# A change to a kernel

A Trainium2 kernel in raw Bass. Each change is traced through the code before it is run; then its result is given, and at the end why.

## The inputs

The reference program's inputs, by name, type and shape:

~~~text
x: float32 [32, 64, 256]
ctx_512: float32 [32, 64, 64]
L0_attn_conv_w: float32 [256, 1, 4]
L0_attn_conv_b: float32 [256]
L0_attn_x_proj_w: float32 [160, 256]
L0_attn_dt_proj_w: float32 [256, 128]
L0_attn_dt_proj_b: float32 [256]
L0_attn_A_log: float32 [256, 16]
L0_attn_D_param: float32 [256]
L0_xattn_Wq: float32 [2048, 256]
L0_xattn_w_kc_q: float32 [16, 128, 192]
L0_xattn_w_kc_kv: float32 [16, 128, 64]
L0_xattn_W_qr: float32 [16, 192, 64]
L0_xattn_W_kr: float32 [16, 64, 64]
L0_xattn_Wo: float32 [256, 2048]
L0_ffn_gate_w: float32 [8, 256]
L0_ffn_w1: float32 [8, 256, 176]
L0_ffn_w2: float32 [8, 176, 256]
L0_ffn_w3: float32 [8, 256, 176]
L0_ffn_sw1: float32 [256, 176]
L0_ffn_sw2: float32 [176, 256]
L0_ffn_sw3: float32 [256, 176]
~~~

## The kernel

This version passes the check below. Parts that the changes do not touch are left out, as marked.

~~~python
import numpy as np
import concourse.bass as bass
import concourse.mybir as mybir
from contextlib import ExitStack
P = 128
D = 256
KD = D // P
T_ALL, SEQ = 2048, 64
GT = 512
NG = T_ALL // GT
TT = GT // P
NB = GT // SEQ
NBP = NB // 2
NS, RANK, TAPS = 16, 128, 4
H, DC, DQ, R = 16, 64, 192, 64
HP = H // 2
QT = 2 * DQ // P
# ... lines 18 to 23 stand in the diff
UNITS = [0, 0, 0, 0, 1, 2, 2, 2, 1, 0, 1, 1, 1, 1, 0, 1, 1, 0, 1, 1, 0, 0]
TAIL_AT = (3, 6)
FRONT = [[], ["split", "abs"], ["log1p"], ["series"], ["dt"], [], [], []]
LOG_AT = 2
X3_EARLY = 1
assert len(UNITS) == HP + 1 + MT and sum(UNITS) == NS
def pool_adds(g):
    return FIRST_ADDS if isinstance(g, int) and g == 0 else POOL_ADDS
def states(step, ahead):
# ... lines 33 to 38 left out
    return 3 * TT // LN_PARTS[k] + 6
CONV_N = KD * TAPS
SPLITS = HP + MT
SP_M, SP_DT, SP_N = 1, 12, 13
SMALL = 1 / 64
SPLIT_N = 4
UNIT_N = 4
TAIL_YT, TAIL_X1, TAIL_N = 2, 4, 4
KV_N = 5
# ... lines 48 to 53 stand in the diff
POOL_ADDS = (1, 2)
DOWN_LAG = 7
GATE_N = 29
FFN_N = 2
def before(g, per, s, depth):
    return g * per + max(0, s + 1 - depth)
CREDIT = {"sync": {"out_done": 16},
# ... lines 61 to 67 stand in the diff
    def at(self, name, n):
        return self[name], n + CREDIT_OF.get(name, 0)
class Steps:
    def __init__(self, eng, s, name, per):
        self.eng, self.s, self.name, self.per, self.k, self.base = eng, s, name, per, 0, 0
    def start(self, round_):
        assert self.k in (0, self.per), (self.k, self.per)
        self.base, self.k = round_ * self.per, 0
        return self
# ... lines 77 to 79 left out
    def at(self, k):
        return self.s.at(self.name, self.base + k)
# ... lines 82 to 84 left out
def build(nc, a, out):
# ... lines 86 to 88 left out
    with ctx:
        def sb(name, shape, dt=f32):
            return ctx.enter_context(nc.sbuf_tensor(name, shape, dt))
        def sem(name):
            return ctx.enter_context(nc.semaphore(name))
        ident = sb("ident", [P, P])
        sel_bc = sb("sel_bc", [96, 2 * NS, P], bf16)
        sel_comb = sb("sel_comb", [96, MT, P], bf16)
        rope_q = sb("rope_q", [P, 2, QT, SEQ])
        rope_k = sb("rope_k", [P, 2, DC])
        conv_w = sb("conv_w", [P, KD, TAPS])
        vecs = sb("vecs", [P, 3, KD])
        conv_b, dt_b, d_par = vecs[:, 0, :], vecs[:, 1, :], vecs[:, 2, :]
        a_neg = sb("a_neg", [P, KD, NS])
        xp_dt = sb("xp_dt", [P, KD, RANK])
        xp_bc = sb("xp_bc", [P, KD, 96])
        dtw = sb("dtw", [RANK, D])
        gate_w = sb("gate_w", [P, KD, E])
# ... lines 107 to 118 stand in the diff
        ln_stats = [sb(f"ln_stats{k}", [P, TT, 6]) for k in range(3)]
        ln_mv = [sb(f"ln_mv{k}", [P, TT, 2]) for k in range(3)]
        ln_s = [sb(f"ln_s{k}", [P, 3, TT]) for k in range(3)]
        conv_in = sb("conv_in", [P, KD, NB, SEQ + TAPS - 1])
        xc = sb("xc", [P, KD, GT])
        dt_ = sb("dt", [P, KD, GT])
        u = sb("u", [P, KD, GT])
        da = sb("da", [P, 2, KD, GT])
# ... lines 127 to 149 left out
        at = [0]
# ... lines 151 to 157 left out
        wq_in = part(H * D, 0).rearrange("p (h d) -> p h d", h=H)
        wkq_in = part(H * DQ).rearrange("p (h d) -> p h d", h=H)
        wo_in = part(H * D, 0).rearrange("p (h d) -> p h d", h=H)
        wkv_in = part(H * DC).rearrange("p (h d) -> p h d", h=H)
        wkr_in = part(H * DC).rearrange("p (h d) -> p h d", h=H)
        wqr_in = part(H * DQ).rearrange("p (h d) -> p h d", h=H)
        prod = part(QT * 2 * GT, 0).rearrange("p (t c n) -> p t c n", t=QT, c=2)
# ... lines 165 to 179 left out
        comb_t = sb("comb_t", [96, GT], bf16)
        bank = [ctx.enter_context(nc.psum_tensor(f"bank{i}", [P, GT], f32)) for i in range(8)]
        dtc_ps, bc_ps = bank[0], bank[1]
        q_ps, r2, r3 = [bank[3], bank[4], bank[5]], bank[6], bank[7]
        x3_ps = [bank[5], bank[6]]
        w2_ps = [bank[2], bank[6]]
        x1_ps = tail_ps = [bank[0], bank[1]]
        z_ps = [bank[2], bank[0]]
# ... lines 188 to 210 stand in the diff
        def _(sp):
            for name, c in CREDIT["sync"].items():
                sp.sem_inc(s[name], c)
            def load(name, dst, src):
                sp.dma_start(dst, src).then_inc(s[name], 16)
            def load_x(g):
                sp.wait_ge(*s.at("tail", g * TAIL_N))
                load("ld_x", x_raw[:, :, :], a["x"][bass.ds(g * GT, GT), :].rearrange("(n p) d -> p n d", p=P))
            def load_ctx(g):
                sp.wait_ge(*s.at("kv", g * KV_N))
                src = a["ctx"][bass.ds(g * GT, GT), :].rearrange("(b l) d -> l b d", l=SEQ)
                for dup in range(2):
                    load("ld_c", kr[dup * SEQ:(dup + 1) * SEQ, :, :], src)
# ... lines 224 to 238 stand in the diff
            load("ld_mix", vecs[:, :, :], a["vecs"])
            load("ld_mix", a_neg[:, :, :], a["a_log"])
            load("ld_mix", xp_dt[:, :, :], a["xp_dt"])
            load("ld_mix", xp_bc[:, :, :], a["xp_bc"])
            load("ld_mix", dtw[:, :], a["dtw"])
            load("ld_mix", sel_bc[:, :, :], a["sel_bc"])
            load("ld_const", rope_k[:, :, :], a["rope_k"])
            load("ld_const", rope_q[:, :, :, :], a["rope_q"])
            load("ld_const", sel_comb[:, :, :], a["sel_comb"])
            load("ld_const", gate_w[:, :, :], a["gate_w"])
            load("ld_const", prio[:, :], a["prio"])
# ... lines 250 to 255 stand in the diff
            load("ld_prep2", wkv_in, a["wkv"])
# ... lines 257 to 276 stand in the diff
        def _(pool):
            for name, c in CREDIT["gpsimd"].items():
                pool.sem_inc(s[name], c)
            for k, (t, val) in enumerate([
                    (conv_in[:, :, :, 0:TAPS - 1], 0.0),
                    (minus_half[:, :], -0.5),
                    (bd[0:SEQ, :, SEQ:], 0.0), (bd[SEQ:, :, 0:SEQ], 0.0),
                    (da[:, :, :, 0:GT:SEQ], 0.0),
# ... lines 285 to 297 left out
            kv = Steps(pool, s, "kv", KV_N)
            def rope_keys(g):
                kv.start(g)
# ... lines 301 to 303 left out
                for lo in (0, DC // 2):
                    hi = DC // 2 - lo
                    kv.mark(nc.gpsimd.tensor_tensor(
                        kr_t[:, :, lo:lo + DC // 2], kr[:, :, hi:hi + DC // 2],
                        rope_k[:, 1:2, lo:lo + DC // 2].to_broadcast([P, NB, DC // 2]), ALU.mult))
                pool.wait_ge(*kv.at(2))
                kv.link(nc.gpsimd.tensor_tensor(kr[:, :, :], kr[:, :, :], cos, ALU.mult))
                for rows, cols in ((slice(0, SEQ), slice(0, DC)), (slice(SEQ, P), slice(DC, P))):
                    kv.link(nc.gpsimd.tensor_tensor(bd[rows, :, cols], kr[rows], kr_t[rows], ALU.add))
            def unit(g, n):
                last = n - ADD_LAG
                if last in pool_adds(g):
                    pool.wait_ge(*s.at("pool_hc", g * NS + last + 1))
# ... lines 317 to 324 left out
                nc.gpsimd.tensor_tensor(h[:, n % SLOTS] if n else y[:, :, :], h[:, n % SLOTS], c,
                                        ALU.mult).then_inc(s["pool_hc"], 1)
            def norm(g, p):
                n = g * HP + p
                pool.wait_ge(*s.at("softmax", n * SM_N + SM_N))
                pool.wait_ge(*s.at("pe_at", n))
                inv = sm_s[:, 2, :].unsqueeze(2).to_broadcast([P, NB, SEQ])
                nc.gpsimd.tensor_tensor(sh, ex, inv, ALU.mult).then_inc(s["pool_at"], 1)
            def ffn_tile(g, m):
                n = g * MT + m
                pool.wait_ge(*s.at("ffn", (n + 1) * FFN_N))
                pool.wait_ge(*s.at("act_g", n + 1))
# ... lines 337 to 358 stand in the diff
                for n in states(HP, ahead):
                    unit(g + 1, n)
# ... lines 361 to 375 stand in the diff
                body(i, True, True)
            body(NG - 2, True, False)
            body(NG - 1, False, False)
        @block.scalar
        def _(act):
            for name, c in CREDIT["scalar"].items():
                act.sem_inc(s[name], c)
            def evict(dst, src, name):
                nc.scalar.activation(dst, src, ACT.Copy).then_inc(s[name], 1)
            act.wait_ge(*s.at("ld_mix", 7 * 16))
            nc.scalar.activation(a_neg[:, :, :], a_neg[:, :, :], ACT.Exp).then_inc(s["a_ready"], 1)
            def front_conv_in(g):
                act.wait_ge(*s.at("pe_x1t", g + 1))
                for k in range(KD):
                    evict(conv_in[:, k, :, TAPS - 1:], x1_ps[k][:, :].rearrange("p (b t) -> p b t", b=NB),
# ... lines 391 to 394 left out
            def front_proj(g):
                act.wait_ge(*s.at("pe_proj", 2 * g + 1))
                evict(dt_raw, dtc_ps[:, :], "act_dt_raw")
                act.wait_ge(*s.at("pe_proj", 2 * g + 2))
                evict(bc_hi, bc_ps[0:96, :], "act_bc_hi")
                evict(bc_parts[0:32, :], bc_ps[0:32, :], "act_bc_part")
# ... lines 401 to 410 left out
            def decay(g, n):
                act.wait_ge(*s.at("unit", before(g, NS, n, 2) * UNIT_N))
                act.wait_ge(*s.at("softplus", g * SP_N + SP_DT))
                for k in range(KD):
                    dst = da[:, n % 2, k, :].rearrange("p (b t) -> p b t", b=NB)[:, :, 1:]
                    src = dt_[:, k, :].rearrange("p (b t) -> p b t", b=NB)[:, :, 1:]
                    nc.scalar.activation(dst, src, ACT.Exp, scale=a_neg[:, k, n:n + 1]).then_inc(s["act_da"], 1)
            def take_b(g, n):
                act.wait_ge(*s.at("pe_b", g * NS + n + 1))
                act.wait_ge(*s.at("unit", before(g, NS, n, 2) * UNIT_N))
                evict(b_sb[:, n % 2, :], bc_ps[:, :], "act_b")
            def take_c(g, n):
                act.wait_ge(*s.at("pe_c", g * NS + n + 1))
                act.wait_ge(*s.at("pool_hc", before(g, NS, n, 2)))
                evict(c_sb[:, n % 2, :], dtc_ps[:, :], "act_c")
            def fetch(g, n):
# ... lines 427 to 445 stand in the diff
                for k in range(KD):
                    evict(x_hi[:, k, :], tail_ps[k][:, :], "act_hq")
            def keys(g):
                act.wait_ge(*s.at("pe_kv", g + 1))
                act.wait_ge(*s.at("pe_sc", g * HP))
                for k, b in enumerate((q_ps[1], r3)):
                    evict(kb[:, 4 * k:4 * k + 4, :], b[:, :].rearrange("p (b c) -> p b c", c=P), "act_kb")
            def pair_qp(g, p):
# ... lines 454 to 456 left out
                evict(qp, r2[:, :], "act_qp")
            def pair_at(g, p):
# ... lines 459 to 461 left out
                evict(at_t, r3[:, :].rearrange("p (b s) -> p b s", b=NBP), "act_at")
            def pair_exp(g, p):
                n = g * HP + p
                act.wait_ge(*s.at("softmax", n * SM_N + SM_MAX))
                act.wait_ge(*s.at("pool_at", n))
# ... lines 467 to 470 left out
            def pair_ctx(g, p):
                n = g * HP + p
                act.wait_ge(*s.at("pe_ctx", n + 1))
                if p == 0:
                    act.wait_ge(*s.at("pe_w2", g * MT))
                evict(ctx_t[:, p, :], r3[:, :], "act_ctx")
            def ffn_tile(g, m):
                n = g * MT + m
                act.wait_ge(*s.at("pe_hu", n + 1))
                act.wait_ge(*s.at("pool_act", before(g, MT, m, 2)))
                nc.scalar.activation(th_f[:, m % 2, :], hu_ps(2 * m)[:, :], ACT.Tanh,
                                     scale=0.5).then_inc(s["act_tf"], 1)
            def ffn_gate(g, m):
                n = g * MT + m
# ... lines 485 to 490 stand in the diff
            front_conv_in(0)
            front_tanh(0)
# ... lines 493 to 502 stand in the diff
                    src = bank[3 + 2 * c + p % 2][:, 0:4 * DC].rearrange("p (b d) -> p b d", b=4)
                    evict(n_mat[:, p, c, 0:4:3, :], src[:, 0:4:3, :], "prep2_out")
                    for b, rows in ((1, slice(0, SEQ)), (2, slice(SEQ, P))):
                        evict(n_mat[rows, p, c, b, :], src[rows, b, :], "prep2_out")
                act.wait_ge(*s.at("pe_prep3", p + 1))
                evict(u_mat[:, p, :], bank[7][:, 0:D], "prep3_out")
            act.wait_ge(*s.at("ld_const", 80))
            evict(gate_hi[:, :, :], gate_w[:, :, :], "gate_split")
# ... lines 511 to 524 stand in the diff
                if ahead:
                    front_conv_in(g + 1)
                for p in range(HP):
                    now = states(p, ahead)
                    pair_qp(g, p)
                    if ahead and p == 0:
                        front_tanh(g + 1)
                    if ahead and p == 1:
                        front_z(g + 1)
                    for n in now[:1]:
                        take_b(g + 1, n)
                    if p:
                        pair_at(g, p - 1)
                    for n in now[:1]:
                        take_c(g + 1, n)
# ... lines 540 to 546 stand in the diff
                        take_b(g + 1, n)
                    if p:
                        pair_ctx(g, p - 1)
                    for n in now[1:]:
                        take_c(g + 1, n)
                        decay(g + 1, n)
                    if ahead and p == 0:
                        front_proj(g + 1)
                pair_at(g, HP - 1)
# ... lines 556 to 558 left out
                for j in range(2):
                    act.wait_ge(*s.at("pe_x3t", 2 * g + j + 1))
                    evict(x_hi[:, :, j * GT // 2:(j + 1) * GT // 2],
                          x3_ps[j][:, :].rearrange("p (k n) -> p k n", k=KD), "act_x3t")
                act.wait_ge(*s.at("pe_logit", g + 1))
                nc.scalar.activation(gt[0][:, :, :], r3[:, 0:TT * E].rearrange("p (t e) -> p t e", e=E),
                                     ACT.Exp, scale=-1.0).then_inc(s["act_ge"], 1)
                for m in range(MT):
                    now = states(HP + 1 + m, ahead)
                    if m == 1:
                        act.wait_ge(*s.at("pe_comb", g + 1))
                        evict(comb_t[:, :], r3[0:96, :], "act_comb")
                        ffn_gate(g, 0)
# ... lines 572 to 579 stand in the diff
                        take_c(g + 1, n)
# ... lines 581 to 588 stand in the diff
                body(i, True)
            body(NG - 1, False)
        @block.vector
        def _(dve):
            for name, c in CREDIT["vector"].items():
                dve.sem_inc(s[name], c)
            V = nc.vector
            ln = [Steps(dve, s, LN_SEM[k][0], ln_out(k)) for k in range(3)]
            def layernorm(k, g, x, xn, part_=0, meanwhile=None):
# ... lines 598 to 617 left out
                for t in tiles:
                    step.mark(V.tensor_scalar(xn[:, t, :], x[:, t, :], mv[:, t, 0:1], w[:, 1, t:t + 1],
                                              ALU.subtract, ALU.mult))
# ... lines 621 to 642 left out
            split = Steps(dve, s, "bc_split", SPLIT_N)
            soft = Steps(dve, s, "softplus", SP_N)
            def front_split(g):
                split.start(g)
                dve.wait_ge(*s.at("act_bc_hi", g + 1))
                dve.wait_ge(*s.at("act_bc_part", g + 1))
                split.link(V.tensor_tensor(bc_r, bc_ps[0:96, :], bc_hi, ALU.subtract))
                split.mark(V.tensor_copy(bc_parts[32:64, :], bc_r[32:64, :]))
                split.link(V.tensor_copy(bc_hi[64:96], bc_r[64:96, :]))
                split.mark(V.tensor_tensor(bc_parts[64:96, :], bc_r[64:96, :], bc_hi[64:96], ALU.subtract))
# ... lines 653 to 657 left out
            def front_log1p(g):
                dve.wait_ge(*s.at("act_e", g + 1))
                soft.link(V.tensor_scalar(sp_c, sp_e[:, :, :], 1.0, -1.0, ALU.add, ALU.add))
                soft.link(V.tensor_tensor(sp_c, sp_e[:, :, :], sp_c, ALU.subtract))
# ... lines 662 to 682 left out
            def add_y(g, n):
                if n > 0 and n not in pool_adds(g):
                    dve.wait_ge(*s.at("pool_hc", g * NS + n + 1))
                    dve.wait_ge(*s.at("y_add", g * (NS - 1) + n - 1))
                    V.tensor_tensor(y[:, :, :], y[:, :, :], h[:, n % SLOTS], ALU.add).then_inc(s["y_add"], 1)
            def unit(g, n):
# ... lines 689 to 700 left out
                if n == SLOTS:
                    dve.wait_ge(*s.at("pool_hc", g * NS + 1))
# ... lines 703 to 721 left out
            def hq_lo(g):
                dve.wait_ge(*s.at("act_hq", (g + 1) * KD))
                for k in range(KD):
                    V.tensor_tensor(x_lo[:, k, :], tail_ps[k][:, :], x_hi[:, k, :].bitcast(f32),
                                    ALU.subtract).then_inc(s["hq_lo"], 1)
            def x3_lo(g, j):
                dve.wait_ge(*s.at("act_x3t", 2 * g + j + 1))
                cols = slice(j * GT // 2, (j + 1) * GT // 2)
                V.tensor_tensor(x_lo[:, :, cols], x3_ps[j][:, :].rearrange("p (k n) -> p k n", k=KD),
                                x_hi[:, :, cols].bitcast(f32), ALU.subtract).then_inc(s["x3_lo"], 1)
            def products(g, p):
                n = g * HP + p
                if p == 0:
                    dve.wait_ge(*s.at("pe_w2", g * MT))
                dve.wait_ge(*s.at("pe_qp", n))
                for t in range(QT):
                    dve.wait_ge(*s.at("pe_qb", n * QT + t + 1))
# ... lines 739 to 750 left out
            def softmax_inv(g, p):
                n = g * HP + p
                dve.wait_ge(*s.at("act_ex", (n + 1) * NB))
                dve.wait_ge(*s.at("pool_at", n))
                sm.mark(V.reciprocal(sm_s[:, 2, :], sm_s[:, 1, :]))
            f = Steps(dve, s, "ffn", FFN_N)
# ... lines 757 to 764 left out
            def route(g):
                gate.start(g)
                tiny = lambda k: g_s[:, k, :]
                wide = lambda k: g_s[:, k, :].unsqueeze(2).to_broadcast([P, TT, E])
# ... lines 769 to 774 left out
                for k, hot in ((0, gt[3]), (1, gt[4])):
                    step(V.tensor_reduce(tiny(k), left[:, :, :], axis=AX.X, op=ALU.max))
                    step(tt(hot[:, :, :], left[:, :, :], wide(k), ALU.is_equal))
                    step(tt(hot[:, :, :], hot[:, :, :], pr, ALU.mult))
                    step(V.tensor_reduce(tiny(2), hot[:, :, :], axis=AX.X, op=ALU.max))
                    step(tt(hot[:, :, :], hot[:, :, :], wide(2), ALU.is_equal))
# ... lines 781 to 787 left out
                for k in range(2):
                    step(tt(tiny(5 + k), tiny(k), tiny(4), ALU.mult))
                    step(V.tensor_scalar(tiny(5 + k), tiny(5 + k), 1.25, None, ALU.mult))
                    step(tt(gt[3 + k][:, :, :], gt[3 + k][:, :, :], wide(5 + k), ALU.mult))
                step(tt(gt[6][:, :, :], gt[3][:, :, :], gt[4][:, :, :], ALU.add))
                step(V.tensor_copy(g_bf[:, 0], gt[6][:, :, :]))
                step(tt(gt[1][:, :, :], gt[6][:, :, :], g_bf[:, 0], ALU.subtract))
# ... lines 795 to 799 left out
            def route_parts(g):
                gate.mark(V.tensor_copy(comb[:, :, 32:32 + E], g_bf[:, 1]))
                gate.mark(V.tensor_tensor(comb[:, :, 64:64 + E], gt[1][:, :, :], g_bf[:, 1], ALU.subtract))
# ... lines 803 to 817 left out
            dve.wait_ge(*s.at("gate_split", 1))
            V.tensor_tensor(gate_lo[:, :, :], gate_w[:, :, :], gate_hi[:, :, :].bitcast(f32),
                            ALU.subtract).then_inc(s["gate_split"], 1)
            tail(0)
            front_ln(1, lambda: hq_lo(0))
            front = {"split": front_split, "abs": front_abs, "log1p": front_log1p,
                     "series": front_series, "dt": front_dt}
            def body(g, ahead, further):
# ... lines 826 to 840 left out
                for j in range(2):
# ... lines 842 to 846 left out
                    layernorm(2, g, x2, xn3, j, (lambda: x3_lo(g, 0)) if j else None)
                for n in states(HP, ahead):
                    unit(g + 1, n)
                x3_lo(g, 1)
# ... lines 851 to 858 left out
                if ahead:
                    tail(g + 1)
                    if further:
                        front_ln(g + 2, lambda: hq_lo(g + 1))
                    else:
                        hq_lo(g + 1)
                dve.wait_ge(*s.at("pe_w2", (g + 1) * MT))
# ... lines 866 to 868 left out
            with dve.Fori(0, NG - 2) as i:
                body(i, True, True)
            body(NG - 2, True, False)
            body(NG - 1, False, False)
        @block.tensor
        def _(pe):
            for name, c in CREDIT["tensor"].items():
                pe.sem_inc(s[name], c)
            mm = nc.tensor.matmul
            def group(b, pairs, name=None):
                for i_, (l, r) in enumerate(pairs):
                    last = mm(b, l, r, start=i_ == 0, stop=i_ == len(pairs) - 1)
                if name:
                    last.then_inc(s[name], 1)
            def passes(hi, lo, k, cols=slice(0, GT)):
                return [(hi, x_hi[:, k, cols]), (hi, x_lo[:, k, cols]), (lo, x_hi[:, k, cols])]
            def to_channels(xn, banks, name, tiles=range(TT)):
                for k in range(KD):
                    for t in tiles:
                        last = nc.tensor.transpose(banks[k][:, t * P:(t + 1) * P], xn[:, t, k * P:(k + 1) * P],
                                                   ident[:, :])
                last.then_inc(s[name], 1)
            def front_x1t(g, wait_lo):
                pe.wait_ge(*s.at("ln1", (g + 1) * ln_out(0)))
                pe.wait_ge(*s.at("act_hq", g * KD))
                if wait_lo:
                    pe.wait_ge(*s.at("hq_lo", g * KD))
# ... lines 896 to 916 left out
            def tail_yt(g):
                pe.wait_ge(*s.at("tail", g * TAIL_N + TAIL_YT))
                for t in range(TT):
                    for k in range(KD):
                        at_ = (t % 2) * D + k * P
                        last = nc.tensor.transpose(tail_ps[t // 2][:, at_:at_ + P], yt[:, k, t * P:(t + 1) * P],
                                                   ident[:, :])
# ... lines 924 to 927 left out
            def keys(g):
                pe.wait_ge(*s.at("kv", (g + 1) * KV_N))
                pe.wait_ge(*s.at("ffn", g * MT * FFN_N))
                pe.wait_ge(*s.at("act_g", g * MT))
                for b in range(NB):
                    last = nc.tensor.transpose((q_ps[1], r3)[b // 4][:, (b % 4) * P:(b % 4 + 1) * P], bd[:, b, :],
                                               ident[:, :])
                last.then_inc(s["pe_kv"], 1)
            def query(g, p):
# ... lines 937 to 944 stand in the diff
                    if p:
                        pe.wait_ge(*s.at("prod_done", (n - 1) * PROD_N + 2 * t + 2))
                    c = slice(t * P, (t + 1) * P)
                    group(q_ps[t][:, :], [pair for k in range(KD) for pair in passes(hi[:, k, c], lo[:, k, c], k)],
                          "pe_qb")
            def latent_query(g, p):
                n = g * HP + p
                pe.wait_ge(*s.at("prod_done", (n + 1) * PROD_N))
# ... lines 953 to 957 left out
                for i_, (t, c) in enumerate(todo):
                    for hd in range(2):
                        blk, tile = (t, t) if hd == 0 else (2 + t, 1 + t)
                        last = mm(r2[hd * DC:(hd + 1) * DC, :], n_mat[:, p, c, blk, :], prod[:, tile, c, :],
                                  start=i_ == 0, stop=i_ == len(todo) - 1)
                last.then_inc(s["pe_qp"], 1)
            def scores(g, p):
# ... lines 965 to 968 left out
                for bp in range(NBP):
                    for o in range(2):
                        b = 2 * bp + o
                        last = mm(r2[o * SEQ:(o + 1) * SEQ, bp * P:(bp + 1) * P], qp[:, b * SEQ:(b + 1) * SEQ],
                                  kb[:, b, :], start=bp == 0, stop=bp == NBP - 1, skip_group_check=True)
                last.then_inc(s["pe_sc"], 1)
            def weights_t(g, p):
                n = g * HP + p
                pe.wait_ge(*s.at("pool_at", n + 1))
# ... lines 978 to 980 left out
                for bp in range(NBP):
                    last = nc.tensor.transpose(r3[:, bp * P:(bp + 1) * P], w[:, bp, :], ident[:, :])
                last.then_inc(s["pe_at"], 1)
            def context(g, p):
                n = g * HP + p
                pe.wait_ge(*s.at("act_at", n + 1))
                for b in range(NB):
                    last = mm(r3[:, b * SEQ:(b + 1) * SEQ], bd[:, b, :],
                              at_t[:, b // 2, (b % 2) * SEQ:(b % 2 + 1) * SEQ],
                              start=b == 0, stop=b == NB - 1, skip_group_check=True)
                last.then_inc(s["pe_ctx"], 1)
            def project(g, p, j):
                pe.wait_ge(*s.at("act_ctx", g * HP + p + 1))
                if p == 0:
                    pe.wait_ge(*s.at("prod_done", (g + 1) * HP * PROD_N))
                for t in (2 * j, 2 * j + 1):
                    last = mm(q_ps[j][:, (t % 2) * D:(t % 2 + 1) * D], ctx_t[:, p, t * P:(t + 1) * P],
                              u_mat[:, p, :], start=p == 0 and t % 2 == 0, stop=p == HP - 1,
                              skip_group_check=True)
                if p == HP - 1:
# ... lines 1001 to 1008 stand in the diff
                cols = slice(j * GT // 2, (j + 1) * GT // 2)
                pairs = [pair for k in range(KD) for pair in passes(hi[:, w, k, :], lo[:, w, k, :], k, cols)]
                for i_, (l, x) in enumerate(pairs):
                    last = mm(hu_ps(use)[:, cols], l, x, start=(j, i_) == (0, 0),
                              stop=(j, i_) == (1, len(pairs) - 1), skip_group_check=True)
                if w and j:
# ... lines 1015 to 1022 stand in the diff
                        pe.wait_ge(*s.at("act_z", (g + 2) * KD))
                else:
                    last_m, last_w = divmod(use - (5 if use < 8 else 3), 2)
                    pe.wait_ge(*s.at("ffn", (g * MT + last_m) * FFN_N + last_w + 1))
                group(hu_ps(use)[:, :], [pair for k in range(KD) for pair in passes(hi[:, w, k, :], lo[:, w, k, :], k)],
                      "pe_hu" if w else None)
            def x3_rows(g, j):
                pe.wait_ge(*s.at("ln3", (g * 2 + j + 1) * ln_out(2)))
                for k in range(KD):
                    for t in range(2):
                        at_ = (2 * k + t) * P
                        last = nc.tensor.transpose(x3_ps[j][:, at_:at_ + P], xn3[:, 2 * j + t, k * P:(k + 1) * P],
                                                   ident[:, :])
                last.then_inc(s["pe_x3t"], 1)
            def logits(g, j):
                pe.wait_ge(*s.at("x3_lo", 2 * g + j + 1))
                pe.wait_ge(*s.at("act_ctx", (g + 1) * HP))
                for t in (2 * j, 2 * j + 1):
                    pairs = [pair for k in range(KD)
                             for pair in passes(gate_hi[:, k, :], gate_lo[:, k, :], k, slice(t * P, (t + 1) * P))]
                    for i_, (w, x) in enumerate(pairs):
                        last = mm(r3[:, t * E:(t + 1) * E], x, w, start=(t, i_) == (0, 0),
                                  stop=(t, i_) == (TT - 1, len(pairs) - 1), skip_group_check=True)
                if j:
                    last.then_inc(s["pe_logit"], 1)
            def ffn_gate(g, m):
                n = g * MT + m
                if m:
                    pe.wait_ge(*s.at("act_g", n))
# ... lines 1052 to 1054 left out
            def ffn_down(g, m, ahead):
                n = g * MT + m
                pe.wait_ge(*s.at("pool_act", n + 1))
                slot = m % RING2
                pe.wait_ge(*s.at(f"ld_w2_{slot}", (g * len(range(slot, MT, RING2)) + m // RING2 + 1) * 16))
                if m == 0:
                    pe.wait_ge(*s.at("ffn", (g * MT + 2) * FFN_N + 1))
                for t in range(TT):
                    last = mm(w2_ps[t // 2][:, (t % 2) * D:(t % 2 + 1) * D], act_h[:, m, t * P:(t + 1) * P],
                              w2[:, slot, :], start=m == 0 and t % 2 == 0, stop=m == MT - 1, skip_group_check=True)
                last.then_inc(s["pe_w2"], 1)
            pe.wait_ge(*s.at("ld_ident", 16))
            front_x1t(0, False)
            pe.wait_ge(*s.at("ld_const", 80))
            pe.wait_ge(*s.at("ld_mix", 7 * 16))
            front_proj(0)
# ... lines 1071 to 1083 stand in the diff
                    rows = slice(c * R, (c + 1) * R)
                    wqr = wqr_in[rows, 2 * p:2 * p + 2, :].rearrange("p h q -> p (h q)")
                    for blk, (tile, hd) in enumerate(((0, 0), (1, 0), (1, 1), (2, 1))):
                        last = mm(bank[3 + 2 * c + p % 2][:, blk * DC:(blk + 1) * DC],
                                  wqr[:, tile * P:(tile + 1) * P], wkr_in[rows, 2 * p + hd, :],
                                  start=blk == 0, stop=blk == 3, skip_group_check=True)
                last.then_inc(s["pe_prep2"], 1)
                if p >= 1:
                    pe.wait_ge(*s.at("prep3_out", p))
                for hd in range(2):
                    last = mm(bank[7][hd * DC:(hd + 1) * DC, 0:D], wkv_in[:, 2 * p + hd, :],
                              wo_in[:, 2 * p + hd, :], start=True, stop=True)
                last.then_inc(s["pe_prep3"], 1)
# ... lines 1097 to 1105 stand in the diff
                    fold_pair(n - NS // 2)
                if n + 1 < NS:
                    send_b(0, n + 1)
                    send_c(0, n + 1)
            tail_yt(0)
            tail_x2t(0)
            pe.wait_ge(*s.at("gate_split", 2))
            pe.wait_ge(*s.at("prep2_out", HP * 6))
            pe.wait_ge(*s.at("prep3_out", HP))
            keys(0)
            def body(g, ahead):
# ... lines 1117 to 1163 left out
                for m in range(MT):
# ... lines 1165 to 1167 left out
                    if m == 1:
                        ffn_up(g, 1, 1, ahead)
                        pe.wait_ge(*s.at("gate", (g + 1) * GATE_N))
                        for t in range(TT):
                            last = nc.tensor.transpose(r3[0:96, t * P:(t + 1) * P], comb[:, t, :], ident[:, :])
# ... lines 1173 to 1182 left out
                    if m >= DOWN_LAG:
                        ffn_down(g, m - DOWN_LAG, ahead)
                ffn_gate(g, MT - 1)
                for m in range(MT - DOWN_LAG, MT):
                    if ahead and m == MT - DOWN_LAG + TAIL_AT[0]:
                        tail_yt(g + 1)
                    if ahead and m == MT - DOWN_LAG + TAIL_AT[1]:
# ... lines 1190 to 1193 left out
            with pe.Fori(0, NG - 1) as i:
                body(i, True)
            body(NG - 1, False)
# ... lines 1197 to 1200 left out
def constants():
    sin_q, cos_q = rope_table(SEQ, DQ)
    sin_k, cos_k = rope_table(SEQ, DC)
    j = np.arange(QT * P) % DQ
    half = DQ // 2
    sin_t = (sin_q[:, (j + half) % DQ] * np.where(j < half, 1.0, -1.0)).T
    rope_q = np.stack([cos_q[:, j].T, sin_t]).reshape(2, QT, P, SEQ).transpose(2, 0, 1, 3)
# ... lines 1208 to 1217 left out
    return {"ident": np.eye(P, dtype=f32), "rope_q": rope_q.astype(f32), "rope_k": rope_k.astype(f32),
# ... lines 1219 to 1221 left out
def laid_out(x, ctx_512, L0_attn_conv_w, L0_attn_conv_b, L0_attn_x_proj_w, L0_attn_dt_proj_w, L0_attn_dt_proj_b,
# ... lines 1223 to 1237 left out
    return {
# ... lines 1239 to 1244 left out
        "wq": n(L0_xattn_Wq).reshape(H, P, D).transpose(1, 0, 2), "wkq": n(L0_xattn_w_kc_q).transpose(1, 0, 2),
        "wo": n(L0_xattn_Wo).reshape(D, H, P).transpose(2, 1, 0), "wkv": n(L0_xattn_w_kc_kv).transpose(1, 0, 2),
        "wkr": n(L0_xattn_W_kr).transpose(2, 0, 1),
        "wqr": np.concatenate([qr, np.roll(qr, -(DQ // 2), axis=2)]),
        "gate_w": halves(n(L0_ffn_gate_w).T), "w2": w2.reshape(MT, P, D),
        "w13": np.stack([packed(L0_ffn_w1, L0_ffn_sw1), packed(L0_ffn_w3, L0_ffn_sw3)], axis=2),
    }
def kernel(**inputs):
# ... lines 1253 to 1256 left out
    aps = {k[3:]: nc.dram_tensor(k, v.shape, mybir.dt.from_np(v.dtype), kind="ExternalInput").ap()
           for k, v in arrays.items()}
    out = nc.dram_tensor("out", (T_ALL, D), mybir.dt.float32, kind="ExternalOutput").ap()
# ... lines 1260 to 1262 left out
~~~

## The check

Each version is built for the chip and then run in the instruction-level simulator with its race detector on. The run must end, and the outputs must be finite and agree with the reference within bounds. A version can fail by a data race, a semaphore race, a deadlock, NaN or inf, wrong values, a read of memory that it has not written, or a refusal by the build. The simulator fills memory that was never written with NaN and refuses most reads of bytes that still belong to an earlier tile. The race detector takes semaphore waits and drains, with what follows from them, as order. Queue order serves between TensorE's matmuls and transposes, except in the row-tile case below; on another engine it does not order a compute instruction's write after an earlier compute instruction's read, whatever the distance. It also counts as data races, when nothing orders them, two engines on one PSUM bank and 32-partition quadrant, reads included; two matmuls from different row tiles of one tiling mode into one bank and quadrant; and two Pool instructions in which different Q7 cores both read or both write the same 16 partitions, the cores being counted from each operand's start partition. A wait on an engine's compute instruction covers its earlier compute instructions. Most reads of SBUF or PSUM bytes last written under another tensor's name are refused, padding included.

## Change 1, to the kernel above

~~~diff
--- before.py
+++ after.py
@@ -18,6 +18,8 @@
 E, HID = 8, 176
 MT = -(-((E + 1) * HID) // P)
 RING, RING2 = 2, 3
+WIDE = KD * QT * P
+SLOT3 = 3
 REGION = 18 * GT
 LOG_FLOOR = 1e-38
 EPS = 1e-5
@@ -48,6 +50,7 @@
 PROD_N = 2 * QT
 SM_MAX, SM_N = 1, 2
 FOLDS = 4
+SPLIT_AT = 3
 SLOTS = 3
 ADD_LAG = 2
 FIRST_ADDS = (1, 3, 5, 7, 9, 11, 13)
@@ -61,7 +64,7 @@
           "tensor": dict.fromkeys(["pe_hu", "pe_ctx", "pe_sc", "pe_w2", "pe_qp", "pe_at", "pe_comb",
                                    "pe_qb"], 1),
           "scalar": dict.fromkeys(["act_g", "act_hq", "act_b", "act_c"], 1),
-          "gpsimd": dict.fromkeys(["w_lo", "pool_at", "pool_act", "pool_hc", "kv"], 1),
+          "gpsimd": dict.fromkeys(["pool_at", "pool_act", "pool_hc", "kv"], 1),
           "vector": dict.fromkeys(["x2_ready", "ffn", "unit", "tail", "y_add"], 1)}
 CREDIT_OF = {name: c for names in CREDIT.values() for name, c in names.items()}
 class Sems(dict):
@@ -107,12 +110,13 @@
         gate_hi, gate_lo = sb("gate_hi", [P, KD, E], f32r), sb("gate_lo", [P, KD, E], f32r)
         prio = sb("prio", [P, E])
         minus_half = sb("minus_half", [P, TT])
-        wf = sb("wf", [P, KD, H * DQ])
         n_mat = sb("n_mat", [P, HP, 2, 4, DC])
         u_mat = sb("u_mat", [P, HP, D])
         w2 = sb("w2", [P, RING2, D])
         w13 = sb("w13", [P, RING, 2, KD, P])
-        w_hi, w_lo = (sb(name, [P, 2, KD * QT * P], f32r) for name in ("w_hi", "w_lo"))
+        w_hl = sb("w_hl", [P, SLOT3, 2, WIDE], f32r)
+        minus_id = sb("minus_id", [P, P], f32r)
+        split_dram = nc.dram_tensor("w_split", (SPLITS, P, 2, WIDE), f32r, kind="Internal").ap()
         x_raw = sb("x_raw", [P, TT, D])
         x1 = sb("x1", [P, TT, D])
         x2 = sb("x2", [P, TT, D])
@@ -188,23 +192,29 @@
         def hu_ps(use):
             return bank[(3, 4, 5, 6, 2)[use]] if use < 5 else bank[3 + (use - 5) % 3]
         names = """ld_ident ld_const ld_mix ld_prep1 ld_prep2 ld_x ld_c ld_w13_0 ld_w13_1 ld_w2_0 ld_w2_1 ld_w2_2 out_done
-            gate_split w_hi w_lo hq_lo x3_lo
+            gate_split hq_lo x3_lo minus_ready
+            fold_hi pe_fold fold_lo w13_hi pe_w13 w13_lo st_w_0 st_w_1 st_w_2 ld_w_0 ld_w_1 ld_w_2
             mem_set a_ready conv_scaled ln1 ln2 ln3 pow1 pow2 pow3
             pe_x1t act_conv_in conv act_tanh xc_ready pe_proj act_dt_raw act_bc_hi act_bc_part bc_split
             pe_z act_z softplus act_e act_ln pe_b pe_c act_c act_b act_da unit pool_hc y_add
             tail pe_yt pe_x2t act_hq
             kv pe_kv act_kb pe_qb prod_done pe_qp act_qp pe_sc softmax act_ex pool_at pe_at act_at pe_ctx
             act_ctx pe_wo x2_ready pe_x3t act_x3t pe_logit act_ge gate pe_comb act_comb pe_hu pe_g act_tf
-            ffn act_g pool_act pe_w2 pe_prep1 pe_prep2 pe_prep3 prep1_out prep2_out prep3_out""".split()
+            ffn act_g pool_act pe_w2 pe_prep1 pe_prep2 pe_prep3 prep2_out prep3_out""".split()
         s = Sems((n, sem(n)) for n in names)
         def split_of(n):
+            slot = n % SLOT3
             if n < HP:
-                wide = KD * QT * P
-                views = [w[:, n % 2, 0:wide].rearrange("p (k c) -> p k c", k=KD) for w in (w_lo, w_hi)]
-                return *views, wf[:, :, n * QT * P:(n + 1) * QT * P]
-            wide = 2 * KD * P
-            views = [w[:, n % 2, 0:wide].rearrange("p (w k c) -> p w k c", w=2, k=KD) for w in (w_lo, w_hi)]
-            return *views, w13[:, (n - HP) % RING]
+                return [w_hl[:, slot, i, :].rearrange("p (k c) -> p k c", k=KD) for i in range(2)]
+            return [w_hl[:, slot, i, 0:2 * KD * P].rearrange("p (w k c) -> p w k c", w=2, k=KD) for i in range(2)]
+        def fold_view(hd, i):
+            view = split_of(hd // 2)[i]
+            return view[:, :, (hd % 2) * DQ:(hd % 2 + 1) * DQ]
+        def w_bytes(n):
+            return WIDE if n < HP else 2 * KD * P
+        def loads_of(g, n):
+            slot = n % SLOT3
+            return f"ld_w_{slot}", (g * len(range(slot, SPLITS, SLOT3)) + n // SLOT3 + 1) * 16
         block = ctx.enter_context(nc.Block())
         LN_SEM = [("ln1", "pow1"), ("ln2", "pow2"), ("ln3", "pow3")]
         @block.sync
@@ -224,15 +234,38 @@
             def load_w2(g, m):
                 sp.wait_ge(*s.at("pe_w2", before(g, MT, m, RING2)))
                 load(f"ld_w2_{m % RING2}", w2[:, m % RING2], a["w2"][m])
-            def stream_ffn(g):
+            def load_w13(m):
+                if m >= RING:
+                    sp.wait_ge(*s.at("pe_w13", m - RING + 1))
+                load(f"ld_w13_{m % RING}", w13[:, m % RING], a["w13"][m])
+            def keep_split(n):
+                if n < HP:
+                    sp.wait_ge(*s.at("fold_lo", 2 * n + 2))
+                else:
+                    sp.wait_ge(*s.at("w13_lo", n - HP + 1))
+                sp.dma_start(split_dram[n, :, :, 0:w_bytes(n)],
+                             w_hl[:, n % SLOT3, :, 0:w_bytes(n)]).then_inc(s[f"st_w_{n % SLOT3}"], 16)
+            def load_split(g, n, fresh=False):
+                if n >= SLOT3 + HP:
+                    sp.wait_ge(*s.at("pe_hu", g * MT + n - SLOT3 - HP + 1))
+                elif n >= SLOT3:
+                    sp.wait_ge(*s.at("pe_qb", (g * HP + n - SLOT3 + 1) * QT))
+                elif not fresh:
+                    sp.wait_ge(*s.at("pe_hu", g * MT - SLOT3 + n + 1))
+                load(f"ld_w_{n % SLOT3}", w_hl[:, n % SLOT3, :, 0:w_bytes(n)],
+                     split_dram[n, :, :, 0:w_bytes(n)])
+            def stream(g, ahead):
+                for n in range(SLOT3, HP):
+                    load_split(g, n)
                 for m in range(MT):
-                    last = HP + m - RING + 1 if m >= RING else 0
-                    sp.wait_ge(*s.at("w_lo", g * SPLITS + last))
-                    load(f"ld_w13_{m % RING}", w13[:, m % RING], a["w13"][m])
+                    load_split(g, HP + m)
                     if m >= DOWN_LAG:
                         load_w2(g, m - DOWN_LAG)
                 for m in range(MT - DOWN_LAG, MT):
                     load_w2(g, m)
+                    if ahead and m == MT - DOWN_LAG + RING2 - 1:
+                        for n in range(SLOT3):
+                            load_split(g + 1, n)
             load_x(0)
             load("ld_ident", ident[:, :], a["ident"])
             load("ld_mix", conv_w[:, :, :], a["conv_w"])
@@ -250,6 +283,10 @@
             load_ctx(0)
             load("ld_prep1", wq_in, a["wq"])
             load("ld_prep1", wkq_in, a["wkq"])
+            for m in range(RING):
+                load_w13(m)
+            for n in range(HP):
+                keep_split(n)
             sp.wait_ge(*s.at("pe_prep1", H))
             sp.wait_ge(*s.at("kv", KV_N))
             load("ld_prep2", wo_in, a["wo"])
@@ -257,20 +294,28 @@
             load("ld_prep2", wkr_in[0:R], a["wkr"])
             load("ld_prep2", wkr_in[R:2 * R], a["wkr"])
             load("ld_prep2", wqr_in, a["wqr"])
+            for m in range(MT):
+                keep_split(HP + m)
+                if m + RING < MT:
+                    load_w13(m + RING)
+            for slot in range(SLOT3):
+                sp.wait_ge(*s.at(f"st_w_{slot}", 16 * (SPLITS // SLOT3)))
+            for n in range(SLOT3):
+                load_split(0, n, fresh=True)
+            load_x(1)
             def store(g):
                 sp.wait_ge(*s.at("x2_ready", (g + 1) * 4))
                 sp.dma_start(out[bass.ds(g * GT, GT), :].rearrange("(n p) d -> p n d", p=P),
                              x2[:, :, :]).then_inc(s["out_done"], 16)
-            load_x(1)
             with sp.Fori(0, NG - 2) as i:
                 load_ctx(i + 1)
-                stream_ffn(i)
+                stream(i, True)
                 load_x(i + 2)
                 store(i)
             load_ctx(NG - 1)
-            stream_ffn(NG - 2)
+            stream(NG - 2, True)
             store(NG - 2)
-            stream_ffn(NG - 1)
+            stream(NG - 1, False)
             store(NG - 1)
             sp.wait_ge(*s.at("out_done", 16 * NG))
         @block.gpsimd
@@ -337,22 +382,15 @@
                 nc.gpsimd.tensor_tensor(act_h[:, m, :], th_f[:, m % 2, :], gw[:, m % 2, :],
                                         ALU.mult).then_inc(s["pool_act"], 1)
             rstd(0, 0)
-            def split_lo(g, n):
-                pool.wait_ge(*s.at("w_hi", g * SPLITS + n + 1))
-                lo, hi, src = split_of(n)
-                nc.gpsimd.tensor_tensor(lo, src, hi.bitcast(f32), ALU.subtract).then_inc(s["w_lo"], 1)
             pool.wait_ge(*s.at("ld_const", 80))
             rope_keys(0)
             for n in range(NS):
                 unit(0, n)
             rstd(1, 0)
-            split_lo(0, 0)
-            split_lo(0, 1)
             rstd(0, 1)
             def body(g, ahead, further):
                 for p in range(HP):
                     norm(g, p)
-                    split_lo(g, p + 2)
                     for n in states(p, ahead):
                         unit(g + 1, n)
                 rstd(2, g)
@@ -361,15 +399,11 @@
                 if ahead:
                     rope_keys(g + 1)
                 for m in range(MT):
-                    if m + 2 < MT:
-                        split_lo(g, HP + m + 2)
                     ffn_tile(g, m)
                     for n in states(HP + 1 + m, ahead):
                         unit(g + 1, n)
                 if ahead:
                     rstd(1, g + 1)
-                    split_lo(g + 1, 0)
-                    split_lo(g + 1, 1)
                     if further:
                         rstd(0, g + 2)
             with pool.Fori(0, NG - 2) as i:
@@ -427,19 +461,6 @@
                 take_b(g, n)
                 decay(g, n)
                 take_c(g, n)
-            def split_hi(g, n):
-                if n >= HP:
-                    m = n - HP
-                    slot = m % RING
-                    act.wait_ge(*s.at(f"ld_w13_{slot}", (g * len(range(slot, MT, RING)) + m // RING + 1) * 16))
-                if n < 2:
-                    act.wait_ge(*s.at("pe_hu", g * MT))
-                elif n < HP + 2:
-                    act.wait_ge(*s.at("pe_qb", (g * HP + n - 1) * QT))
-                else:
-                    act.wait_ge(*s.at("pe_hu", g * MT + n - HP - 1))
-                _, hi, src = split_of(n)
-                evict(hi, src, "w_hi")
             def tail_hq(g):
                 act.wait_ge(*s.at("pe_x2t", g + 1))
                 act.wait_ge(*s.at("pe_hu", g * MT))
@@ -485,6 +506,8 @@
                 act.wait_ge(*s.at("pe_g", n + 1))
                 act.wait_ge(*s.at("pool_act", before(g, MT, m, 2)))
                 evict(gw[:, m % 2, :], r3[:, :], "act_g")
+            act.wait_ge(*s.at("ld_ident", 16))
+            nc.scalar.mul(minus_id[:, :], ident[:, :], -1.0).then_inc(s["minus_ready"], 1)
             act.wait_ge(*s.at("a_ready", 1))
             nc.scalar.mul(a_neg[:, :, :], a_neg[:, :, :], -1.0).then_inc(s["a_ready"], 1)
             act.wait_ge(*s.at("a_ready", 2))
@@ -493,10 +516,25 @@
             front_proj(0)
             front_z(0)
             front_log(0)
-            def fold_query(hd):
+            def slot_free(n):
+                if n >= SLOT3:
+                    act.wait_ge(*s.at(f"st_w_{n % SLOT3}", 16 * (n // SLOT3)))
+            def folded(hd):
+                return bank[3 + hd % 2][:, 0:KD * DQ].rearrange("p (k c) -> p k c", k=KD)
+            def fold_hi(hd):
                 act.wait_ge(*s.at("pe_prep1", hd + 1))
-                for k in range(KD):
-                    evict(wf[:, k, hd * DQ:(hd + 1) * DQ], bank[3 + hd % 2][:, k * DQ:(k + 1) * DQ], "prep1_out")
+                slot_free(hd // 2)
+                evict(fold_view(hd, 1), folded(hd), "fold_hi")
+            def fold_lo(hd):
+                act.wait_ge(*s.at("pe_fold", hd + 1))
+                evict(fold_view(hd, 0), folded(hd), "fold_lo")
+            def w13_hi(m):
+                act.wait_ge(*s.at(f"ld_w13_{m % RING}", (m // RING + 1) * 16))
+                slot_free(HP + m)
+                evict(split_of(HP + m)[1], w13[:, m % RING], "w13_hi")
+            def w13_lo(m):
+                act.wait_ge(*s.at("pe_w13", m + 1))
+                evict(split_of(HP + m)[0], bank[2][:, :].rearrange("p (w k c) -> p w k c", w=2, k=KD), "w13_lo")
             def fold_pair(p):
                 act.wait_ge(*s.at("pe_prep2", p + 1))
                 for c in range(2):
@@ -511,14 +549,21 @@
             act.wait_ge(*s.at("mem_set", 8))
             fetch(0, 0)
             for n in range(NS):
+                m = n - SPLIT_AT
+                if 0 <= m < MT:
+                    w13_hi(m)
                 for hd in range(FOLDS * n, min(FOLDS * n + FOLDS, H)):
-                    fold_query(hd)
+                    fold_hi(hd)
+                    if hd:
+                        fold_lo(hd - 1)
+                    if hd == H - 1:
+                        fold_lo(hd)
                 if n >= NS // 2:
                     fold_pair(n - NS // 2)
                 if n + 1 < NS:
                     fetch(0, n + 1)
-            split_hi(0, 0)
-            split_hi(0, 1)
+                if 0 <= m < MT:
+                    w13_lo(m)
             tail_hq(0)
             keys(0)
             def body(g, ahead):
@@ -540,7 +585,6 @@
                     pair_exp(g, p)
                     if ahead and p == LOG_AT:
                         front_log(g + 1)
-                    split_hi(g, p + 2)
                     for n in now[:1]:
                         decay(g + 1, n)
                     for n in now[1:]:
@@ -572,8 +616,6 @@
                     for n in now:
                         take_b(g + 1, n)
                     ffn_tile(g, m)
-                    if m + 2 < MT:
-                        split_hi(g, HP + m + 2)
                     if m >= 2:
                         ffn_gate(g, m - 1)
                     for n in now:
@@ -581,8 +623,6 @@
                         decay(g + 1, n)
                 ffn_gate(g, MT - 1)
                 if ahead:
-                    split_hi(g + 1, 0)
-                    split_hi(g + 1, 1)
                     tail_hq(g + 1)
                     keys(g + 1)
             with act.Fori(0, NG - 1) as i:
@@ -937,8 +977,8 @@
                 n = g * HP + p
                 if p == 0:
                     pe.wait_ge(*s.at("hq_lo", (g + 1) * KD))
-                pe.wait_ge(*s.at("w_lo", g * SPLITS + p + 1))
-                lo, hi, _ = split_of(p)
+                pe.wait_ge(*s.at(*loads_of(g, p)))
+                lo, hi = split_of(p)
                 for t in range(QT):
                     if p == 0 and t == 1:
                         pe.wait_ge(*s.at("act_kb", 2 * g + 1))
@@ -1001,8 +1041,8 @@
                     last.then_inc(s["pe_wo"], 1)
             def half_up(g, m, w, j):
                 use = 2 * m + w
-                pe.wait_ge(*s.at("w_lo", g * SPLITS + HP + m + 1))
-                lo, hi, _ = split_of(HP + m)
+                pe.wait_ge(*s.at(*loads_of(g, HP + m)))
+                lo, hi = split_of(HP + m)
                 pe.wait_ge(*s.at("x3_lo", 2 * g + j + 1))
                 if use < 2:
                     pe.wait_ge(*s.at("x2_ready", g * 4 + use + 1))
@@ -1015,8 +1055,8 @@
                     last.then_inc(s["pe_hu"], 1)
             def ffn_up(g, m, w, ahead):
                 use = 2 * m + w
-                pe.wait_ge(*s.at("w_lo", g * SPLITS + HP + m + 1))
-                lo, hi, _ = split_of(HP + m)
+                pe.wait_ge(*s.at(*loads_of(g, HP + m)))
+                lo, hi = split_of(HP + m)
                 if use < 5:
                     pe.wait_ge(*s.at("x3_lo", 2 * g + 2))
                     if ahead:
@@ -1071,13 +1111,27 @@
             front_z(0)
             def fold_query(hd):
                 if hd >= 2:
-                    pe.wait_ge(*s.at("prep1_out", (hd - 1) * KD))
+                    pe.wait_ge(*s.at("fold_lo", hd - 1))
                 for k in range(KD):
                     last = mm(bank[3 + hd % 2][:, k * DQ:(k + 1) * DQ], wq_in[:, hd, k * P:(k + 1) * P],
-                              wkq_in[:, hd, :], start=k == 0, stop=k == KD - 1, skip_group_check=True)
+                              wkq_in[:, hd, :], start=k == 0, stop=False, skip_group_check=True)
                 last.then_inc(s["pe_prep1"], 1)
+            def fold_rest(hd):
+                pe.wait_ge(*s.at("fold_hi", hd + 1))
+                mm(bank[3 + hd % 2][:, 0:KD * DQ].rearrange("p (k c) -> p k c", k=KD), minus_id[:, :],
+                   fold_view(hd, 1), start=False, stop=True, skip_group_check=True).then_inc(s["pe_fold"], 1)
+            def w13_whole(m):
+                pe.wait_ge(*s.at(f"ld_w13_{m % RING}", (m // RING + 1) * 16))
+                if m:
+                    pe.wait_ge(*s.at("w13_lo", m))
+                mm(bank[2][:, :], ident[:, :], w13[:, m % RING].rearrange("p w k c -> p (w k c)"), start=True,
+                   stop=False)
+            def w13_rest(m):
+                pe.wait_ge(*s.at("w13_hi", m + 1))
+                mm(bank[2][:, :], minus_id[:, :], w_hl[:, (HP + m) % SLOT3, 1, 0:2 * KD * P], start=False,
+                   stop=True).then_inc(s["pe_w13"], 1)
             def fold_pair(p):
-                pe.wait_ge(*s.at("prep1_out", H * KD))
+                pe.wait_ge(*s.at("fold_lo", H))
                 if p >= 2:
                     pe.wait_ge(*s.at("prep2_out", (p - 1) * 6))
                 for c in range(2):
@@ -1097,9 +1151,19 @@
             send_b(0, 0)
             send_c(0, 0)
             pe.wait_ge(*s.at("ld_prep1", 32))
+            pe.wait_ge(*s.at("minus_ready", 1))
             for n in range(NS):
+                m = n - SPLIT_AT
+                if 0 <= m < MT:
+                    w13_whole(m)
                 for hd in range(FOLDS * n, min(FOLDS * n + FOLDS, H)):
                     fold_query(hd)
+                    if hd:
+                        fold_rest(hd - 1)
+                    if hd == H - 1:
+                        fold_rest(hd)
+                if 0 <= m < MT:
+                    w13_rest(m)
                 if n == NS // 2:
                     pe.wait_ge(*s.at("ld_prep2", 5 * 16))
                 if n >= NS // 2:
~~~

### Trace

1. The diff in order.
- Constants: WIDE = 2·3·128 = 768, SLOT3 = 3, SPLIT_AT = 3; the credit of `w_lo` goes.
- SBUF: `wf`, `w_hi`, `w_lo` go; `w_hl` [128, 3, 2, 768] and `minus_id` come; DRAM `split_dram` of 21 entries comes.
- Semaphores: `fold_hi`, `pe_fold`, `fold_lo`, `w13_hi`, `pe_w13`, `w13_lo`, `st_w_*`, `ld_w_*`, `minus_ready` come; `w_hi`, `w_lo`, `prep1_out` go.
- Sync: `load_w13`, `keep_split`, `load_split`, `stream`, and a longer prologue.
- Pool: every `split_lo` goes.
- Scalar: `minus_id`, `fold_hi`, `fold_lo`, `w13_hi`, `w13_lo` in the prologue; every `split_hi` goes.
- Tensor: `query`, `half_up`, `ffn_up` wait on `ld_w_*`; `fold_rest`, `w13_whole`, `w13_rest` are added on banks 2, 3, 4.

2. Sizes. MT = ceil(9·176/128) = 13, HP = 8, SPLITS = 21, so each slot holds 7 splits. Per partition, `wf` (24576 B) and the two split tensors (12288 B) leave; `w_hl` (18432 B) and `minus_id` (512 B) enter. SBUF use falls by 17920 B, which closes the question of room.

3. `minus_id`. Scalar waits `ld_ident` at 16, writes it and raises `minus_ready`; Tensor waits for 1 before its loop. The first reader is ordered after the writer, under the same name.

4. Banks 3 and 4 in the fold. `fold_query(hd)` starts with `start=k == 0`; by the Trainium skill's PSUM page that clears the bits of the whole bank on the written quadrants. The k = 1 matmul uses other columns, finds clear bits and overwrites. `fold_rest` then adds −hi onto both halves. Its wait is `fold_hi` at hd+1, `fold_lo(hd)` waits `pe_fold` at hd+1, and `fold_query(hd)` waits `fold_lo` at hd−1, the count after head hd−2 of the same bank. No two engines meet in the bank.

5. Bank 2. `w13_whole(0)` waits only for its load, while `front_z(0)` used bank 2 as `z_ps[0]`. Could Scalar still be reading it? Tensor reaches n = 3 only after `fold_rest(10)`, which waits for `fold_hi` at 11. Scalar issues that after its `front_z(0)`, and a wait on a compute instruction covers earlier compute instructions of its engine. Closed.

6. Slot reuse in the prologue. The guard is `act.wait_ge(*s.at(f"st_w_{n % SLOT3}", 16 * (n // SLOT3)))`. Heads 0 to 5 fill splits 0, 1, 2 with no wait. Head 6 is split 3, slot 0: `st_w_0` at 16, meaning the store of split 0, which needs `fold_lo` at 2. Scalar's order there is `fold_hi(5)`, `fold_lo(4)`, `fold_hi(6)`, so `fold_lo` stands at 5. It passes. Head 10 is split 5, slot 2: `st_w_2` at 16, the store of split 2, `fold_lo` at 6. At that point heads 0 to 8 have their lo, count 9. It passes.

7. The first w13 split on Scalar. The loop reads:
`m = n - SPLIT_AT`, `if 0 <= m < MT: w13_hi(m)`, and only then `for hd in range(FOLDS * n, ...)`, with `fold_lo(hd - 1)` after `fold_hi(hd)`.
By trip:
- n = 0: heads 0–3, lo 0, 1, 2; `fold_lo` = 3.
- n = 1: heads 4–7, lo 3 to 6; `fold_lo` = 7.
- n = 2: heads 8–11, lo 7 to 10; `fold_lo` = 11.
- n = 3: `w13_hi(0)` comes first.
Question: can `w13_hi(0)` start with `fold_lo` at 11? It calls `slot_free(8)`: slot 8 % 3 = 2, target 16·(8 // 3) = 32. Two stores must have completed on `st_w_2`, those of splits 2 and 5.

8. The store of split 5. Sync runs `keep_split(n)` in order; for n = 5 it does `sp.wait_ge(*s.at("fold_lo", 2 * n + 2))`, target 12. The twelfth increment is `fold_lo(11)`, one `evict` and one increment each. On Scalar `fold_lo(11)` is issued only in the head loop of n = 3, at hd = 12, behind `w13_hi(0)`. So Scalar waits for `st_w_2` = 32, Sync waits for `fold_lo` = 12, and the increment sits behind Scalar's own wait.

9. Could anything else supply either count? `fold_lo` is raised only in Scalar's `fold_lo`, and `st_w_2` only in `keep_split`. Neither name is in CREDIT, and `at` would add a credit to the target as well. The `if hd == H - 1` branch flushes a lo only at head 15. The split of head 11 is left pending at the end of trip n = 2 whatever the timing. `st_w_2` stays at 16. Scalar's queue is FIFO, so no later eviction overtakes the wait.

10. What the others do then. Tensor can issue `w13_whole(0)`: `load_w13(0)` was sent before the stores. It can issue `fold_query(12)` (`fold_lo` at 11, met) and then `fold_rest(11)` (`fold_hi` at 12, met). `fold_query(13)` waits for `fold_lo` at 12, so Tensor stops too. Sync stops at split 5. Pool and Vector soon lack `act_b` and `act_c` of later states. Nobody breaks the cycle.

11. Remaining places, briefly. `load_split(g, n)` for n = 3..7 waits `pe_qb` for (g·8 + n − 2)·3, the last read of split n − 3. Those for n from 11 on wait `pe_hu` at g·13 + n − 10, the count after tile n − 11. n = 8, 9, 10 fall in the `pe_qb` branch and cover splits 5, 6, 7. The reload for g+1 waits `pe_hu` at 13(g+1) − 2 + n, covering splits 18, 19, 20. `loads_of` counts 7 per group for each slot. These agree, but are not reached.

12. Weighing. No access issued before the stop shows a race in the printed lines: banks 2, 3, 4 are ordered by steps 4 and 5, slots by step 6. The cycle of steps 7 and 8 is certain on every schedule, as it consists of in-order queues and fixed counts. The forecast is a hang in the prologue at `w13_hi(0)`, with Scalar waiting for `st_w_2` = 32 and Sync for `fold_lo` = 12.

Verdict before the run: it deadlocks (chance of passing: 3 in 100).

### Result

The version was refused by the build.

~~~text
ValueError: only gpsimd can initiate dmas that cast (dtypes that differ, or float32r to float32r), but attempted to cast in_=AP(tensor=SBTensorHandle(name='w_hl', shape=VecI64([128, 3, 2, 768]), dtype=dt.float32r, base_partition=0, manual_sbuf_range=None, manual_base_name=None, donated_from=None), offset=0, ap=[[4608, 128], [768, 2], [1, 768]], const_val=None, runtime_checks=(), dep_tracking_offset=None) to out=AP(tensor=DRamTensorHandle(name='w_split', shape=VecI64([21, 128, 2, 768]), dtype=dt.float32r, base_partition=0, manual_sbuf_range=None, manual_base_name=None, donated_from=None), offset=0, ap=[[1536, 128], [768, 2], [1, 768]], const_val=None, runtime_checks=(), dep_tracking_offset=None)
  line 1324, in kernel: build(nc, aps, out)
  line 220, in build: @block.sync
  line 289, in _: keep_split(n)
  line 246, in keep_split: sp.dma_start(split_dram[n, :, :, 0:w_bytes(n)],
~~~

## Trying a fix

The message refuses the Sync store in `keep_split`: source `w_hl` and destination `w_split` are both float32r, and a float32r pair counts as a cast, which only gpsimd may issue. The `f32r` in the `split_dram` line and the uncast `w_hl` slice cause it. `load_split` has the same slip in the other direction. Both sides must be float32 views, since the copy only moves already rounded bytes; this keeps the Sync queue. The refusal stopped the build before the deadlock of steps 7 to 9 could show: `w13_hi(0)` waits for `st_w_2` = 32, while the store of split 5 waits for `fold_lo` = 12, raised behind it. A repair must place `w13_hi(m)` after the head loop, so that slots are claimed in split order.

~~~diff
--- before.py
+++ after.py
@@ -117,5 +117,5 @@
         w_hl = sb("w_hl", [P, SLOT3, 2, WIDE], f32r)
         minus_id = sb("minus_id", [P, P], f32r)
-        split_dram = nc.dram_tensor("w_split", (SPLITS, P, 2, WIDE), f32r, kind="Internal").ap()
+        split_dram = nc.dram_tensor("w_split", (SPLITS, P, 2, WIDE), f32, kind="Internal").ap()
         x_raw = sb("x_raw", [P, TT, D])
         x1 = sb("x1", [P, TT, D])
@@ -245,5 +245,5 @@
                     sp.wait_ge(*s.at("w13_lo", n - HP + 1))
                 sp.dma_start(split_dram[n, :, :, 0:w_bytes(n)],
-                             w_hl[:, n % SLOT3, :, 0:w_bytes(n)]).then_inc(s[f"st_w_{n % SLOT3}"], 16)
+                             w_hl[:, n % SLOT3, :, 0:w_bytes(n)].bitcast(f32)).then_inc(s[f"st_w_{n % SLOT3}"], 16)
             def load_split(g, n, fresh=False):
                 if n >= SLOT3 + HP:
@@ -253,5 +253,5 @@
                 elif not fresh:
                     sp.wait_ge(*s.at("pe_hu", g * MT - SLOT3 + n + 1))
-                load(f"ld_w_{n % SLOT3}", w_hl[:, n % SLOT3, :, 0:w_bytes(n)],
+                load(f"ld_w_{n % SLOT3}", w_hl[:, n % SLOT3, :, 0:w_bytes(n)].bitcast(f32),
                      split_dram[n, :, :, 0:w_bytes(n)])
             def stream(g, ahead):
@@ -551,6 +551,4 @@
             for n in range(NS):
                 m = n - SPLIT_AT
-                if 0 <= m < MT:
-                    w13_hi(m)
                 for hd in range(FOLDS * n, min(FOLDS * n + FOLDS, H)):
                     fold_hi(hd)
@@ -559,4 +557,6 @@
                     if hd == H - 1:
                         fold_lo(hd)
+                if 0 <= m < MT:
+                    w13_hi(m)
                 if n >= NS // 2:
                     fold_pair(n - NS // 2)
~~~

Both DMAs now move float32 to float32. At n = 3 Scalar raises `fold_lo` to 16 before `w13_hi(0)`, so the store of split 5 can finish. Tensor issues `w13_rest(0)` after its heads and before its sends, which matches Scalar's order. SBUF use is unchanged. The risks are a rule on float32r operands whose bytes arrive by a float32 DMA, and the read of an open accumulation group in `fold_hi`; neither is settled by a printed line. Chance of passing: 70 in 100.

The patched version passed the check.

The run confirms that the float32 views are accepted and that the reordered prologue ends with agreeing outputs; it was not run on a chip. The patch cures both faults, though no run tested the reorder alone. It gives up rounding the first w13 tile ahead of the heads of trip n = 3. "A repair must place `w13_hi(m)` after the head loop" is too strong: raising `fold_lo(11)` before `w13_hi(0)` would also break the cycle (not run). "Both sides must be float32 views" is too strong as well: gpsimd could issue the casting DMA (not run). Of the two risks, the read of an open group has an answer for the hardware: the Trainium skill's PSUM page says that hardware allows a synchronised read of a partial sum in the middle of a group.

## Why change 1 failed

The deciding rule is on the Trainium skill's DMA page: a float32r source is read as float32, so a float32r destination always casts, and a cast needs a DMA issued from gpsimd. Before the change no DMA touched the split tensors: Scalar and Pool wrote `w_hi` and `w_lo`, Tensor read them, and the load of `w13` went into a float32 tensor.

The trace in hindsight. No step tested the dtypes of the new DMAs. Step 1 lists `split_dram` and `w_hl` without their dtype, and steps 6, 8 and 11 take `keep_split` and `load_split` only as waits and counts. That a float32r DMA on sync is legal was assumed, although both declarations name `f32r`.

Steps 7 to 9 recount correctly. The patched version removes their cycle by its last two hunks; the hang itself was not run, since the build stopped first. The forecast of a hang in step 12 is therefore false as an outcome: it ranked a later fault first.

To carry over. When a change adds a DMA from sync or scalar that touches a float32r tensor, compare the dtypes of both sides first: a float32r destination counts as a cast even from float32r, and only gpsimd may issue it.
